# A change to a kernel

A Trainium2 kernel in raw Bass. Each change is traced through the code before it is run; then its result is given, and at the end why.

## The inputs

From the reference program:

~~~python
kernel_name = 'mk_xattn_seq_d2_seqx_r8_737aa5'
~~~

The reference program's inputs, by name, type and shape:

~~~text
x: float32 [16, 128, 256]
ctx_2048: float32 [16, 128, 256]
mask_Bx1xSxS2_ff0: float32 [16, 1, 128, 128]
L0_xattn_Wq: float32 [256, 256]
L0_xattn_bq: float32 [256]
L0_xattn_Wk: float32 [256, 64]
L0_xattn_bk: float32 [64]
L0_xattn_Wv: float32 [256, 64]
L0_xattn_bv: float32 [64]
L0_xattn_Wo: float32 [256, 256]
L0_xattn_bo: float32 [256]
L0_xattn_gamma: float32 [256]
L0_xattn_beta: float32 [256]
L1_xattn_Wq: float32 [256, 256]
L1_xattn_bq: float32 [256]
L1_xattn_Wk: float32 [256, 64]
L1_xattn_bk: float32 [64]
L1_xattn_Wv: float32 [256, 64]
L1_xattn_bv: float32 [64]
L1_xattn_Wo: float32 [256, 256]
L1_xattn_bo: float32 [256]
L1_xattn_gamma: float32 [256]
L1_xattn_beta: float32 [256]
~~~

## The kernel

This version passes the check below.

~~~python
from contextlib import ExitStack
import concourse.bass as bass
import numpy as np
from concourse import mybir
F32 = mybir.dt.float32
BF16 = mybir.dt.bfloat16
I32 = mybir.dt.int32
ALU = mybir.AluOpType
ACT = mybir.ActivationFunctionType
AX = mybir.AxisListType
P = 128
LAYERS, BATCH, L, S, D = 2, 16, 128, 128, 256
HEADS, KV, HD = 32, 8, 8
GROUP = HEADS // KV
KT = D // P
UNITS = LAYERS * BATCH
PARTS = 3
TERM_ROWS = PARTS * PARTS * HD
STACK_ROWS = TERM_ROWS + PARTS
RING = 4
HALF = KV // 2
KVD = KV * HD
SCALE = float(HD) ** -0.5
EPS = 1e-6
TWO_ONES = float(np.array([0x3F803F80], np.uint32).view(np.float32)[0])
LAG = 15
AHEAD = 3
V_AHEAD = 1
X_GROUP = 4
S_BANKS = 3
INPUT_GROUPS = ((0, 1), (1, 2), (2, 4), (4, 8), (8, 12), (12, 16))
MAXT_STEPS, FLIP_STEPS, NORM_STEPS, LN_STEPS = 3, 4, 4, 4
STACK_DMAS = 2
LEAD = KT * D
VW = 4 * HD
def live(u):
    return 0 <= u < UNITS
def place(u):
    return u // BATCH, u % BATCH
def reads_before(u):
    return 6 * min(u, BATCH) + 4 * max(u - BATCH, 0)
def input_group(b):
    return next(n for n, (first, end) in enumerate(INPUT_GROUPS) if first <= b < end)
def need(engine, sem, count):
    if count > 0:
        engine.wait_ge(sem, count)
def cross_attention(nc, x, inputs, mask, lead, w_q1, w_kv, w_o, rows, out):
    with ExitStack() as ctx:
        def sb(name, shape, dt):
            return ctx.enter_context(nc.sbuf_tensor(name, shape, dt))
        def sem(name):
            return ctx.enter_context(nc.semaphore(name))
        def sems(name, count):
            return [sem(f"{name}{n}") for n in range(count)]
        q_scratch = nc.dram_tensor("q_scratch", (UNITS, PARTS, P, KT * L), BF16).ap()
        k_scratch = nc.dram_tensor("k_scratch", (BATCH, LAYERS, HD, PARTS, KV * S), BF16).ap()
        x_sb = sb("x_sb", [P, BATCH, D], F32)
        in_sb = sb("in_sb", [P, BATCH, 2, KT, L], F32)
        mask_sb = sb("mask_sb", [P, BATCH, S], F32)
        lead_sb = sb("lead_sb", [P, LEAD + LAYERS * KT + 1], F32)
        wq1_sb = sb("wq1_sb", [P, LEAD], F32)
        wkv_sb = sb("wkv_sb", [P, KT, 2, LAYERS * KVD], F32)
        wo_sb = sb("wo_sb", [P, LAYERS, KT, D], F32)
        bq_scaled = sb("bq_scaled", [P, LAYERS * KT], F32)
        bv_sb = sb("bv_sb", [P, LAYERS, KVD], F32)
        rows_sb = sb("rows_sb", [P, LAYERS, 3 * D], F32)
        identf = sb("identf", [P, P], F32)
        awake = sb("awake", [P, 4 * P], BF16)
        qT = sb("qT", [P, 2, KT * L], F32)
        kT = sb("kT", [P, 2, S], F32)
        q_rest = sb("q_rest", [P, 2, KT * L], F32)
        k_rest = sb("k_rest", [P, 2, S], F32)
        q_parts = sb("q_parts", [P, 2, PARTS, KT * L], BF16)
        k_parts = sb("k_parts", [P, 2, PARTS, S], BF16)
        q_stack = sb("q_stack", [P, RING, HEADS, L], BF16)
        k_stack = sb("k_stack", [P, RING, KV, S], BF16)
        row_max = sb("row_max", [P, 2, HEADS], F32)
        max_parts = sb("max_parts", [PARTS * HEADS, 2, L], BF16)
        v_ones = sb("v_ones", [P, RING, KV * VW + 2 * HD], F32)
        v_later = sb("v_later", [P, BATCH, KV * VW + 2 * HD], F32)
        probs = sb("probs", [P, 2, KV, GROUP * L], F32)
        o_sb = sb("o_sb", [P, 16 * VW], F32)
        recip = sb("recip", [P, HEADS], F32)
        attn = sb("attn", [P, D], F32)
        attnT = sb("attnT", [P, KT, L], F32)
        x_bo = sb("x_bo", [P, D], F32)
        z = sb("z", [P, D], F32)
        stats = sb("stats", [P, 6], F32)
        mean_var = sb("mean_var", [P, 2], F32)
        var_eps = sb("var_eps", [P, 1], F32)
        minus_half = sb("minus_half", [P, 1], F32)
        rstd = sb("rstd", [P, 1], F32)
        normed = sb("normed", [P, D], F32)
        scaled = sb("scaled", [P, D], F32)
        y = sb("y", [P, 2, D], F32)
        mask_sum = sb("mask_sum", [P, HEADS], F32)
        mask_any = sb("mask_any", [1, 1], F32)
        mask_flag = sb("mask_flag", [1, 1], I32)
        def bank(name):
            return ctx.enter_context(nc.psum_tensor(name, [P, 512], F32))
        s_bank = [bank(f"s_bank{n}") for n in range(S_BANKS)]
        t_bank = [bank("t_bank0"), bank("t_bank1")]
        oT_bank = bank("oT_bank")
        qkv_bank = bank("qkv_bank")
        misc_bank = bank("misc_bank")
        maxT_ps = misc_bank[0:HEADS, 0:L]
        rest_ps = misc_bank[0:HEADS, L:2 * L]
        proj_ps = misc_bank[:, 0:D]
        def project_bank(u):
            return t_bank[u - 1] if u in (1, 2) else qkv_bank
        lead_loaded = sem("lead_loaded")
        wq1_loaded = sem("wq1_loaded")
        wkv_loaded = sem("wkv_loaded")
        bv_loaded = sem("bv_loaded")
        rows_loaded = sem("rows_loaded")
        wo_loaded = sem("wo_loaded")
        masks_loaded = sem("masks_loaded")
        x_loaded = sems("x_loaded", BATCH // X_GROUP)
        inputs_loaded = sems("inputs_loaded", len(INPUT_GROUPS))
        stacks_loaded = sems("stacks_loaded", RING)
        q_stored = sems("q_stored", 2)
        k_stored = sems("k_stored", 2)
        max_rows_loaded = sems("max_rows_loaded", 2)
        y_left = sems("y_left", 2)
        awake_set = sem("awake_set")
        ident_step = sem("ident_step")
        consts_set = sem("consts_set")
        k_padded = sem("k_padded")
        v_padded = sem("v_padded")
        v_later_padded = sem("v_later_padded")
        sum_cleared = sem("sum_cleared")
        bias_scaled = sem("bias_scaled")
        sum_found = sem("sum_found")
        sumT_ready = sem("sumT_ready")
        any_found = sem("any_found")
        flag_ready = sem("flag_ready")
        qkv_projected = sem("qkv_projected")
        qk_read = sem("qk_read")
        q_split = sems("q_split", 2)
        k_split = sems("k_split", 2)
        v_ready = sem("v_ready")
        scores_ready = sem("scores_ready")
        max_done = sem("max_done")
        maxT_ready = sem("maxT_ready")
        max_high = sem("max_high")
        maxT_step = sem("maxT_step")
        scoresT_ready = sem("scoresT_ready")
        exp_done = sem("exp_done")
        oT_ready = sem("oT_ready")
        flip_step = sem("flip_step")
        proj_ready = sem("proj_ready")
        x_bo_ready = sem("x_bo_ready")
        norm_step = sem("norm_step")
        ln_step = sem("ln_step")
        yT_ready = sem("yT_ready")
        yT_copied = sem("yT_copied")
        def split(engine, f, rest, parts, step, done):
            engine.tensor_tensor(rest, f, parts[0], ALU.subtract).then_inc(step, 1)
            engine.tensor_tensor(parts[1], f, parts[0], ALU.subtract).then_inc(step, 1)
            engine.wait_ge(step, done + 2)
            engine.tensor_tensor(parts[2], rest, parts[1], ALU.subtract).then_inc(step, 1)
        def split_qk(engine, u):
            two = u % 2
            need(engine, qk_read, reads_before(u) + 4)
            split(engine, qT[:, two], q_rest[:, two], [q_parts[:, two, n] for n in range(PARTS)],
                  q_split[two], PARTS * (u // 2))
            if u < BATCH:
                need(engine, qk_read, reads_before(u + 1))
                split(engine, kT[:, two], k_rest[:, two], [k_parts[:, two, n] for n in range(PARTS)],
                      k_split[two], PARTS * (u // 2))
        def blocks_of(v):
            return v[:, :, 0:KV * VW].rearrange("p r (h c) -> p r h c", c=VW)
        block = ctx.enter_context(nc.Block())
        rows_d = rows.rearrange("(a n) -> a n", a=LAYERS)
        def load_inputs(engine, group):
            first, end = INPUT_GROUPS[group]
            engine.dma_start(in_sb[:, first:end].rearrange("p b a k l -> p (b a k l)"),
                             inputs[:, first:end].rearrange("p b a k l -> p (b a k l)")).then_inc(inputs_loaded[group], 16)
        @block.sync
        def _(sp):
            sp.dma_start(lead_sb[:], lead).then_inc(lead_loaded, 16)
            sp.dma_start(wkv_sb[:].rearrange("p k a n -> p (k a n)"), w_kv).then_inc(wkv_loaded, 16)
            sp.dma_start(mask_sb[:].rearrange("p b s -> p (b s)"), mask).then_inc(masks_loaded, 16)
            load_inputs(sp, 2)
            def store_parts(u):
                two = u % 2
                sp.wait_ge(q_split[two], PARTS * (u // 2 + 1))
                sp.dma_start(q_scratch[u].rearrange("a p n -> p a n"), q_parts[:, two]).then_inc(q_stored[two], 16)
                if u < BATCH:
                    sp.wait_ge(k_split[two], PARTS * (u // 2 + 1))
                    for part in range(PARTS):
                        sp.dma_start(k_scratch[u, :, :, part].rearrange("a d (h s) -> (a d) h s", h=KV),
                                     k_parts[:, two, part]).then_inc(k_stored[two], 16)
            def load_stacks(u):
                layer, b = place(u)
                slot, two = u % RING, u % 2
                need(sp, scoresT_ready, KV * (u - RING + 1))
                if u < RING:
                    sp.wait_ge(k_padded, 1)
                sp.wait_ge(q_stored[two], 16 * (u // 2 + 1))
                sp.dma_start(q_stack[0:TERM_ROWS, slot].rearrange("p h l -> p (h l)"),
                             q_scratch[u].rearrange("a (d h) n -> (a d) (h n)", d=HD).unsqueeze(1)
                             .broadcast_to([PARTS * HD, PARTS, HEADS * L])).then_inc(stacks_loaded[slot], 16)
                if layer == 0:
                    sp.wait_ge(k_stored[two], 16 * PARTS * (u // 2 + 1))
                sp.dma_start(k_stack[0:TERM_ROWS, slot].rearrange("p h l -> p (h l)"),
                             k_scratch[b, layer].rearrange("d a n -> (d a) n").partition_broadcast(PARTS)
                             ).then_inc(stacks_loaded[slot], 16)
            def load_max_rows(u):
                slot, two = u % RING, u % 2
                need(sp, scoresT_ready, KV * (u - RING + 1))
                sp.wait_ge(maxT_step, MAXT_STEPS * (u + 1))
                sp.dma_start(q_stack[TERM_ROWS:STACK_ROWS, slot], max_parts[:, two]).then_inc(max_rows_loaded[two], 16)
            def store_y(u):
                sp.wait_ge(ln_step, LN_STEPS * (u + 1))
                sp.dma_start(out[u - BATCH], y[:, u % 2]).then_inc(y_left[u % 2], 16)
            for t in range(-AHEAD, UNITS + 5):
                if live(t - 1):
                    load_max_rows(t - 1)
                if BATCH <= t - 4 < UNITS:
                    store_y(t - 4)
                if live(t + 2):
                    load_stacks(t + 2)
                if live(t + AHEAD):
                    store_parts(t + AHEAD)
                if t in (-2, 2, 6):
                    load_inputs(sp, 3 + (t + 2) // 4)
                if t == 0:
                    sp.dma_start(rows_sb[:], rows_d[:, 0:3 * D].partition_broadcast(P)).then_inc(rows_loaded, 16)
                if t > 0 and t % X_GROUP == 1 and t < BATCH:
                    sp.dma_start(x_sb[:, t - 1:t - 1 + X_GROUP],
                                 x[t - 1:t - 1 + X_GROUP].rearrange("b l d -> l b d")).then_inc(x_loaded[t // X_GROUP], 16)
                if t == 1:
                    sp.dma_start(wo_sb[:].rearrange("p a k n -> p (a k n)"), w_o).then_inc(wo_loaded, 16)
                if t == 3:
                    sp.dma_start(wq1_sb[:], w_q1).then_inc(wq1_loaded, 16)
            for two in range(2):
                sp.wait_ge(y_left[two], 16 * BATCH // 2)
                sp.wait_ge(q_stored[two], 16 * UNITS // 2)
                sp.wait_ge(k_stored[two], 16 * PARTS * BATCH // 2)
        @block.gpsimd
        def _(pool):
            nc.gpsimd.memset(awake[:], 0.0).then_inc(awake_set, 1)
            nc.gpsimd.memset(identf[:], 0.0).then_inc(ident_step, 1)
            pool.wait_ge(ident_step, 1)
            nc.gpsimd.affine_select(out=identf[:], in_=identf[:], compare_op=ALU.not_equal, fill=1.0, base=0,
                                    pattern=[[-1, P]], channel_multiplier=1).then_inc(ident_step, 1)
            nc.gpsimd.memset(mask_sum[:], 0.0).then_inc(sum_cleared, 1)
            nc.gpsimd.memset(minus_half[:], -0.5).then_inc(consts_set, 1)
            nc.gpsimd.memset(v_later[:], 0.0).then_inc(v_later_padded, 1)
            pool.wait_ge(v_later_padded, 1)
            nc.gpsimd.memset(blocks_of(v_later)[:, :, :, 3 * HD:4 * HD], 1.0).then_inc(v_later_padded, 1)
            def layer_norm(u):
                layer, b = place(u)
                if u == 0:
                    pool.wait_ge(consts_set, 1)
                done = LN_STEPS * u
                pool.wait_ge(norm_step, NORM_STEPS * (u + 1))
                nc.gpsimd.tensor_tensor(rstd[:], var_eps[:], minus_half[:], ALU.pow).then_inc(ln_step, 1)
                pool.wait_ge(ln_step, done + 1)
                nc.gpsimd.tensor_scalar(normed[:], z[:], mean_var[:, 0:1], rstd[:, 0:1],
                                        ALU.subtract, ALU.mult).then_inc(ln_step, 1)
                pool.wait_ge(ln_step, done + 2)
                nc.gpsimd.tensor_tensor(scaled[:], normed[:], rows_sb[:, layer, D:2 * D], ALU.mult).then_inc(ln_step, 1)
                if layer == 1:
                    need(pool, y_left[u % 2], 16 * ((u - BATCH) // 2))
                pool.wait_ge(ln_step, done + 3)
                nc.gpsimd.tensor_tensor(x_sb[:, b] if layer == 0 else y[:, u % 2], scaled[:],
                                        rows_sb[:, layer, 2 * D:3 * D], ALU.add).then_inc(ln_step, 1)
            def add_bo(u):
                layer, b = place(u)
                if u == 0:
                    pool.wait_ge(rows_loaded, 16)
                if layer == 0 and b % X_GROUP == 0:
                    pool.wait_ge(x_loaded[b // X_GROUP], 16)
                if layer == 1:
                    pool.wait_ge(ln_step, LN_STEPS * (b + 1))
                need(pool, norm_step, NORM_STEPS * (u - 1) + 1)
                nc.gpsimd.tensor_tensor(x_bo[:], x_sb[:, b], rows_sb[:, layer, 0:D], ALU.add).then_inc(x_bo_ready, 1)
            for t in range(-AHEAD, UNITS + 5):
                if live(t - 4):
                    layer_norm(t - 4)
                if live(t - 3):
                    add_bo(t - 3)
                if 2 <= t + AHEAD < UNITS:
                    split_qk(pool, t + AHEAD)
        @block.scalar
        def _(act):
            load_inputs(act, 0)
            load_inputs(act, 1)
            act.dma_start(bv_sb[:], rows_d[:, 3 * D:3 * D + KVD].partition_broadcast(P)).then_inc(bv_loaded, 16)
            def exp(g):
                if not live(g // KV):
                    return
                u, kv = g // KV, g % KV
                act.wait_ge(scoresT_ready, g + 1)
                need(act, oT_ready, 2 * (u - 2) + kv // HALF + 1)
                nc.scalar.activation(probs[:, u % 2, kv], t_bank[kv % 2][:], ACT.Exp).then_inc(exp_done, 1)
            def read_q(u, k):
                layer, two = u // BATCH, u % 2
                if k == 0:
                    act.wait_ge(qkv_projected, u + 1)
                    need(act, q_split[two], PARTS * (u // 2))
                    need(act, q_stored[two], 16 * (u // 2))
                for q in (qT[:, two, k * L:(k + 1) * L], q_parts[:, two, 0, k * L:(k + 1) * L]):
                    nc.scalar.activation(q, project_bank(u)[:, k * L:(k + 1) * L], ACT.Identity,
                                         bias=bq_scaled[:, layer * KT + k:layer * KT + k + 1],
                                         scale=SCALE).then_inc(qk_read, 1)
            def read_k(u):
                two = u % 2
                need(act, k_split[two], PARTS * (u // 2))
                need(act, k_stored[two], 16 * PARTS * (u // 2))
                for k in (kT[:, two], k_parts[:, two, 0]):
                    nc.scalar.activation(k, project_bank(u)[:, D:D + S], ACT.Identity,
                                         bias=lead_sb[:, LEAD + LAYERS * KT:]).then_inc(qk_read, 1)
            def max_first(u):
                act.wait_ge(maxT_ready, u + 1)
                need(act, max_rows_loaded[u % 2], 16 * (u // 2))
                nc.scalar.activation(max_parts[0:HEADS, u % 2], maxT_ps, ACT.Copy).then_inc(max_high, 1)
            def copy_yT(b):
                act.wait_ge(yT_ready, b + 1)
                nc.scalar.activation(in_sb[:, b, 0].rearrange("p k l -> p (k l)"), qkv_bank[:, 0:KT * L],
                                     ACT.Copy).then_inc(yT_copied, 1)
            def sum_mask():
                act.wait_ge(masks_loaded, 16)
                act.wait_ge(sum_cleared, 1)
                nc.scalar.activation(probs[:, 0, 0:KV // 2].rearrange("p h n -> p (h n)"),
                                     mask_sb[:].rearrange("p b s -> p (b s)"), ACT.Abs,
                                     accum_out=mask_sum[:, 0:1]).then_inc(sum_found, 1)
            act.wait_ge(lead_loaded, 16)
            nc.scalar.activation(bq_scaled[:], lead_sb[:, LEAD:LEAD + LAYERS * KT], ACT.Copy,
                                 scale=SCALE).then_inc(bias_scaled, 1)
            act.wait_ge(bias_scaled, 1)
            for t in range(-AHEAD, UNITS + 5):
                g = KV * t - LAG
                exp(g)
                exp(g + 1)
                if live(t - 1):
                    max_first(t - 1)
                exp(g + 2)
                if live(t + AHEAD):
                    read_q(t + AHEAD, 0)
                exp(g + 3)
                if live(t + AHEAD):
                    read_q(t + AHEAD, 1)
                exp(g + 4)
                if t + AHEAD < BATCH:
                    read_k(t + AHEAD)
                if t == -AHEAD:
                    sum_mask()
                    act.wait_ge(sum_found, 1)
                exp(g + 5)
                exp(g + 6)
                exp(g + 7)
                if 0 <= t - 4 < BATCH:
                    copy_yT(t - 4)
        @block.vector
        def _(dve):
            nc.vector.memset(k_stack[64:96].rearrange("p r h l -> p (r h l)").bitcast(F32), TWO_ONES).then_inc(k_padded, 1)
            nc.vector.memset(v_ones[:], 0.0).then_inc(v_padded, 1)
            dve.wait_ge(v_padded, 1)
            nc.vector.memset(blocks_of(v_ones)[:, :, :, 3 * HD:4 * HD], 1.0).then_inc(v_padded, 1)
            def flag():
                dve.wait_ge(sumT_ready, 1)
                nc.vector.tensor_reduce(mask_any[:], misc_bank[0:1, 0:P], AX.X, ALU.max).then_inc(any_found, 1)
                dve.wait_ge(any_found, 1)
                nc.vector.tensor_scalar(mask_flag[:], mask_any[:], 0.0, None, ALU.not_equal).then_inc(flag_ready, 1)
            def maximum(u, kv):
                if not live(u):
                    return
                dve.wait_ge(scores_ready, KV * u + kv + 1)
                if kv == 0:
                    need(dve, maxT_ready, u - 1)
                nc.vector.tensor_reduce(row_max[:, u % 2, GROUP * kv:GROUP * (kv + 1)],
                                        s_bank[(KV * u + kv) % S_BANKS][:].rearrange("p (g s) -> p g s", g=GROUP),
                                        AX.X, ALU.max, negate=True).then_inc(max_done, 1)
            def max_rows(u):
                high, mid, low = (max_parts[HEADS * n:HEADS * (n + 1), u % 2] for n in range(PARTS))
                dve.wait_ge(max_high, u + 1)
                nc.vector.tensor_tensor(mid, maxT_ps, high, ALU.subtract).then_inc(maxT_step, 1)
                nc.vector.tensor_tensor(rest_ps, maxT_ps, high, ALU.subtract).then_inc(maxT_step, 1)
                dve.wait_ge(maxT_step, MAXT_STEPS * u + 2)
                nc.vector.tensor_tensor(low, rest_ps, mid, ALU.subtract).then_inc(maxT_step, 1)
            def blocks(v):
                return v.rearrange("p (b n c) -> p b n c", b=4, n=4)
            def flip_o(u):
                dve.wait_ge(oT_ready, 2 * (u + 1))
                nc.vector.transpose(blocks(o_sb[:]), oT_bank[:].rearrange("p (n b l) -> p b n l", n=4, b=4)
                                    ).then_inc(flip_step, 1)
            def reciprocal(u):
                dve.wait_ge(flip_step, FLIP_STEPS * u + 1)
                o = o_sb[:].rearrange("p (n c) -> p n c", c=2 * HD)
                nc.vector.reciprocal(recip[:], o[:, :, HD]).then_inc(flip_step, 1)
            def normalise(u):
                dve.wait_ge(flip_step, FLIP_STEPS * u + 2)
                o = o_sb[:].rearrange("p (n c) -> p n c", c=2 * HD)
                nc.vector.tensor_tensor(attn[:].rearrange("p (n d) -> p n d", d=HD), o[:, :, 0:HD],
                                        recip[:].unsqueeze(2).broadcast_to([P, HEADS, HD]), ALU.mult).then_inc(flip_step, 1)
            def flip_attn(u):
                dve.wait_ge(flip_step, FLIP_STEPS * u + 3)
                need(dve, proj_ready, u)
                nc.vector.transpose(attnT[:].rearrange("p k (b l) -> p b k l", b=4),
                                    attn[:].rearrange("p (b k c) -> p b k c", b=4, k=KT)).then_inc(flip_step, 1)
            def residual(u):
                dve.wait_ge(proj_ready, u + 1)
                dve.wait_ge(x_bo_ready, u + 1)
                need(dve, ln_step, LN_STEPS * (u - 1) + 2)
                nc.vector.tensor_tensor(z[:], proj_ps, x_bo[:], ALU.add).then_inc(norm_step, 1)
                dve.wait_ge(norm_step, NORM_STEPS * u + 1)
                nc.vector.bn_stats(stats[:], z[:]).then_inc(norm_step, 1)
            def variance(u):
                dve.wait_ge(norm_step, NORM_STEPS * u + 2)
                nc.vector.bn_aggr(mean_var[:], stats[:]).then_inc(norm_step, 1)
                dve.wait_ge(norm_step, NORM_STEPS * u + 3)
                nc.vector.tensor_scalar(var_eps[:], mean_var[:, 1:2], EPS, None, ALU.add).then_inc(norm_step, 1)
            def values(b):
                v_ps = project_bank(b + 2)[:, D + S:D + 2 * S]
                def heads(v):
                    return v.rearrange("p (h d) -> p h d", d=HD)
                if b == 0:
                    dve.wait_ge(bv_loaded, 16)
                    dve.wait_ge(v_padded, 2)
                    dve.wait_ge(v_later_padded, 2)
                dve.wait_ge(qk_read, reads_before(b + 3))
                need(dve, oT_ready, 2 * (b - RING + 1))
                for layer, to in ((0, v_ones[:, b % RING]), (1, v_later[:, b])):
                    nc.vector.tensor_tensor(to[:, 2 * HD:].rearrange("p (h c) -> p h c", c=VW)[:, :, 0:HD],
                                            heads(v_ps[:, layer * KVD:(layer + 1) * KVD]), heads(bv_sb[:, layer]),
                                            ALU.add).then_inc(v_ready, 1)
            for t in range(-AHEAD, UNITS + 5):
                if t == -AHEAD:
                    split_qk(dve, 0)
                    flag()
                if t == -AHEAD + 1:
                    split_qk(dve, 1)
                maximum(t, 0)
                if live(t - 4):
                    variance(t - 4)
                maximum(t, 1)
                if live(t - 3):
                    flip_o(t - 3)
                maximum(t, 2)
                if live(t - 3):
                    reciprocal(t - 3)
                if live(t - 1):
                    max_rows(t - 1)
                maximum(t, 3)
                if live(t - 3):
                    normalise(t - 3)
                maximum(t, 4)
                if live(t - 3):
                    flip_attn(t - 3)
                maximum(t, 5)
                if 0 <= t + V_AHEAD < BATCH:
                    values(t + V_AHEAD)
                maximum(t, 6)
                maximum(t, 7)
                if live(t - 3):
                    residual(t - 3)
        @block.tensor
        def _(pe):
            def scores(u, kv, masked):
                if not live(u):
                    return
                layer, b = place(u)
                slot, n = u % RING, KV * u + kv
                to = s_bank[n % S_BANKS]
                if kv == 0:
                    pe.wait_ge(stacks_loaded[slot], 16 * STACK_DMAS * (u // RING + 1))
                need(pe, max_done, n - S_BANKS + 1)
                for g in range(GROUP):
                    mm = nc.tensor.matmul(to[:, g * S:(g + 1) * S],
                                          q_stack[0:TERM_ROWS, slot, GROUP * kv + g], k_stack[0:TERM_ROWS, slot, kv],
                                          start=(g == 0), stop=(g == GROUP - 1 and not masked), skip_group_check=True)
                if masked:
                    mm = nc.tensor.matmul(to[:].rearrange("p (g s) -> p g s", g=GROUP), identf[:],
                                          mask_sb[:, b:b + 1].broadcast_to([P, GROUP, S]),
                                          start=False, stop=True, skip_group_check=True)
                mm.then_inc(scores_ready, 1)
            def scoresT(g, masked):
                if not live(g // KV):
                    return
                u, kv = g // KV, g % KV
                slot, two = u % RING, u % 2
                if g == 0:
                    pe.wait_ge(qk_read, reads_before(AHEAD))
                    pe.wait_ge(v_ready, 2)
                if kv == 0:
                    pe.wait_ge(max_rows_loaded[two], 16 * (u // 2 + 1))
                need(pe, exp_done, g - 1)
                mm = nc.tensor.matmul(t_bank[kv % 2][:], k_stack[0:STACK_ROWS, slot, kv],
                                      q_stack[0:STACK_ROWS, slot, GROUP * kv:GROUP * (kv + 1)],
                                      start=True, stop=not masked)
                if masked:
                    mm = nc.tensor.matmul(t_bank[kv % 2][:].rearrange("p (g l) -> p g l", g=GROUP),
                                          mask_sb[:, u % BATCH], identf[:].unsqueeze(1).broadcast_to([P, GROUP, L]),
                                          start=False, stop=True)
                mm.then_inc(scoresT_ready, 1)
            def project(u):
                layer, b = place(u)
                to = project_bank(u)
                if u == 0:
                    pe.wait_ge(lead_loaded, 16)
                if u == BATCH:
                    pe.wait_ge(wq1_loaded, 16)
                if u >= AHEAD:
                    pe.wait_ge(qk_read, reads_before(u))
                    need(pe, v_ready, 2 * min(u - 2, BATCH))
                need(pe, yT_copied, min(u - AHEAD - 4, BATCH))
                if layer == 0 and b == INPUT_GROUPS[input_group(b)][0]:
                    pe.wait_ge(inputs_loaded[input_group(b)], 16)
                w = (lead_sb if layer == 0 else wq1_sb)[:, 0:LEAD].rearrange("p (k n) -> p k n", k=KT)
                for n in range(KT):
                    for k in range(KT):
                        mm = nc.tensor.matmul(to[:, n * L:(n + 1) * L], w[:, k, n * P:(n + 1) * P], in_sb[:, b, 0, k],
                                              start=(n == 0 and k == 0), stop=(k == KT - 1), skip_group_check=True)
                if u == 0:
                    pe.wait_ge(wkv_loaded, 16)
                if layer == 0:
                    for k in range(KT):
                        mm = nc.tensor.matmul(to[:, D:D + S], wkv_sb[:, k, 0], in_sb[:, b, 1, k],
                                              start=False, stop=(k == KT - 1), skip_group_check=True)
                if 0 <= u - 2 < BATCH:
                    for k in range(KT):
                        mm = nc.tensor.matmul(to[:, D + S:D + 2 * S], in_sb[:, u - 2, 1, k], wkv_sb[:, k, 1],
                                              start=False, stop=(k == KT - 1), skip_group_check=True)
                mm.then_inc(qkv_projected, 1)
            def transpose_max(u):
                pe.wait_ge(max_done, KV * (u + 1))
                if live(u - 3):
                    pe.wait_ge(norm_step, NORM_STEPS * (u - 3) + 1)
                else:
                    need(pe, maxT_step, MAXT_STEPS * u)
                nc.tensor.transpose(maxT_ps, row_max[:, u % 2], identf[:]).then_inc(maxT_ready, 1)
            def probs_v(u, half):
                layer, b = place(u)
                pe.wait_ge(exp_done, KV * u + HALF * (half + 1))
                if half == 0:
                    need(pe, flip_step, FLIP_STEPS * (u - 1) + 1)
                    pe.wait_ge(v_ready, 2 * min(u + 1, BATCH))
                for odd in range(2):
                    for j in range(HALF):
                        kv = half * HALF + j
                        first = kv * VW + 2 * HD * (1 - odd)
                        v = v_ones[:, b % RING, first:first + VW] if layer == 0 else v_later[:, b, first:first + VW]
                        mm = nc.tensor.matmul(
                            oT_bank[32 * j:32 * (j + 1), half * 2 * L:(half + 1) * 2 * L].rearrange("p (a l) -> p a l", a=2), v,
                            probs[:, u % 2, kv].rearrange("p (a c l) -> p c a l", a=2, c=2)[:, odd],
                            start=(odd == 0), stop=(odd == 1), skip_group_check=True)
                mm.then_inc(oT_ready, 1)
            def project_out(u, t):
                layer = u // BATCH
                pe.wait_ge(flip_step, FLIP_STEPS * (u + 1))
                if u == 0:
                    pe.wait_ge(wo_loaded, 16)
                if live(t - 1):
                    pe.wait_ge(maxT_step, MAXT_STEPS * t)
                else:
                    need(pe, norm_step, NORM_STEPS * (u - 1) + 1)
                for k in range(KT):
                    mm = nc.tensor.matmul(proj_ps, attnT[:, k], wo_sb[:, layer, k], start=(k == 0), stop=(k == KT - 1))
                mm.then_inc(proj_ready, 1)
            def transpose_y(b, t):
                pe.wait_ge(ln_step, LN_STEPS * (b + 1))
                need(pe, qk_read, reads_before(min(t + AHEAD + 1, UNITS)))
                need(pe, v_ready, 2 * min(t + AHEAD - 1, BATCH))
                for k in range(KT):
                    mm = nc.tensor.transpose(qkv_bank[:, k * L:(k + 1) * L], x_sb[:, b, k * P:(k + 1) * P], identf[:])
                mm.then_inc(yT_ready, 1)
            def phase(t, masked):
                g = KV * t - LAG
                scores(t, 0, masked)
                scoresT(g, masked)
                if live(t - 3):
                    probs_v(t - 3, 1)
                scores(t, 1, masked)
                scoresT(g + 1, masked)
                if live(t - 1):
                    transpose_max(t - 1)
                scores(t, 2, masked)
                scoresT(g + 2, masked)
                if live(t + AHEAD):
                    project(t + AHEAD)
                scores(t, 3, masked)
                scoresT(g + 3, masked)
                scores(t, 4, masked)
                scoresT(g + 4, masked)
                if live(t - 2):
                    probs_v(t - 2, 0)
                scores(t, 5, masked)
                scoresT(g + 5, masked)
                scores(t, 6, masked)
                scoresT(g + 6, masked)
                if live(t - 3):
                    project_out(t - 3, t)
                scores(t, 7, masked)
                scoresT(g + 7, masked)
                if 0 <= t - 4 < BATCH:
                    transpose_y(t - 4, t)
            pe.wait_ge(awake_set, 1)
            for n in range(9):
                nc.tensor.matmul(s_bank[n % 2][:], awake[:, 0:P], awake[:], start=True, stop=True)
            project(0)
            project(1)
            pe.wait_ge(ident_step, 2)
            pe.wait_ge(sum_found, 1)
            nc.tensor.transpose(misc_bank[0:HEADS, 0:P], mask_sum[:], identf[:]).then_inc(sumT_ready, 1)
            project(2)
            pe.wait_ge(flag_ready, 1)
            any_mask = pe.value_load(mask_flag[0:1, 0:1])
            with pe.If(any_mask):
                for t in range(UNITS + 4):
                    phase(t, True)
            with pe.Else():
                for t in range(UNITS + 4):
                    phase(t, False)
def kernel(**inputs):
    import concourse.bacc as bacc
    from concourse.bass_utils import run_bass_kernel_spmd
    def both(name):
        return [np.asarray(inputs[f"L{n}_xattn_{name}"]) for n in range(LAYERS)]
    def by_partition(w):
        return w.reshape(KT, P, -1).transpose(1, 0, 2).reshape(P, -1)
    q_order = np.arange(D).reshape(HEADS // 2, 2, HD).transpose(1, 2, 0).reshape(-1)
    k_order = np.arange(KVD).reshape(KV, HD).T.reshape(-1)
    x, context = np.asarray(inputs["x"]), np.asarray(inputs["ctx_2048"])
    w_q = [by_partition(w[:, q_order]) for w in both("Wq")]
    b_q = [b[q_order].reshape(KT, P).T for b in both("bq")]
    b_k = np.concatenate([b[k_order] for b in both("bk")])[:, None]
    transposed = np.stack([x, context]).transpose(3, 1, 0, 2).reshape(KT, P, BATCH, 2, L)
    arrays = {
        "x": x,
        "inputs": transposed.transpose(1, 2, 3, 0, 4),
        "mask": np.asarray(inputs["mask_Bx1xSxS2_ff0"])[:, 0].transpose(1, 0, 2).reshape(L, BATCH * S),
        "lead": np.concatenate([w_q[0], *b_q, b_k], axis=1),
        "w_q1": w_q[1],
        "w_kv": by_partition(np.concatenate([w[:, k_order] for w in both("Wk")] + both("Wv"), axis=1)),
        "w_o": np.concatenate([by_partition(w) for w in both("Wo")], axis=1),
        "rows": np.stack([np.concatenate(r) for r in zip(both("bo"), both("gamma"), both("beta"), both("bv"))]),
    }
    arrays["rows"] = arrays["rows"].reshape(-1)
    nc = bacc.Bacc("TRN2", target_bir_lowering=False, num_devices=1)
    arrays = {name: np.ascontiguousarray(a) for name, a in arrays.items()}
    args = [nc.dram_tensor(name, a.shape, mybir.dt.from_np(a.dtype), kind="ExternalInput").ap()
            for name, a in arrays.items()]
    result = nc.dram_tensor("result", (BATCH, L, D), F32, kind="ExternalOutput").ap()
    cross_attention(nc, *args, result)
    done = run_bass_kernel_spmd(nc, [arrays], core_ids=[0])
    return done.results[0]["result"]
~~~

## The check

Each version is built for the chip and then run in the instruction-level simulator with its race detector on. The run must end, and the outputs must be finite and agree with the reference within bounds. A version can fail by a data race, a semaphore race, a deadlock, NaN or inf, wrong values, a read of memory that it has not written, or a refusal by the build. The simulator fills memory that was never written with NaN and refuses most reads of bytes that still belong to an earlier tile.

## Change 1, to the kernel above

~~~diff
--- before.py
+++ after.py
@@ -24,13 +24,14 @@
 EPS = 1e-6
 TWO_ONES = float(np.array([0x3F803F80], np.uint32).view(np.float32)[0])
 LAG = 15
-AHEAD = 3
+AHEAD = 4
 V_AHEAD = 1
-X_GROUP = 4
+V_BEHIND = AHEAD - V_AHEAD
+X_GROUP = 2
 S_BANKS = 3
-INPUT_GROUPS = ((0, 1), (1, 2), (2, 4), (4, 8), (8, 12), (12, 16))
 MAXT_STEPS, FLIP_STEPS, NORM_STEPS, LN_STEPS = 3, 4, 4, 4
 STACK_DMAS = 2
+EARLY = 3
 LEAD = KT * D
 VW = 4 * HD
 def live(u):
@@ -39,8 +40,6 @@
     return u // BATCH, u % BATCH
 def reads_before(u):
     return 6 * min(u, BATCH) + 4 * max(u - BATCH, 0)
-def input_group(b):
-    return next(n for n, (first, end) in enumerate(INPUT_GROUPS) if first <= b < end)
 def need(engine, sem, count):
     if count > 0:
         engine.wait_ge(sem, count)
@@ -107,17 +106,18 @@
         rest_ps = misc_bank[0:HEADS, L:2 * L]
         proj_ps = misc_bank[:, 0:D]
         def project_bank(u):
-            return t_bank[u - 1] if u in (1, 2) else qkv_bank
+            return {1: t_bank[0], 2: t_bank[1], 3: oT_bank}.get(u, qkv_bank)
         lead_loaded = sem("lead_loaded")
         wq1_loaded = sem("wq1_loaded")
         wkv_loaded = sem("wkv_loaded")
         bv_loaded = sem("bv_loaded")
-        rows_loaded = sem("rows_loaded")
-        wo_loaded = sem("wo_loaded")
+        rows_loaded = sems("rows_loaded", LAYERS)
+        wo_loaded = sems("wo_loaded", LAYERS)
         masks_loaded = sem("masks_loaded")
         x_loaded = sems("x_loaded", BATCH // X_GROUP)
-        inputs_loaded = sems("inputs_loaded", len(INPUT_GROUPS))
+        inputs_loaded = sems("inputs_loaded", BATCH)
         stacks_loaded = sems("stacks_loaded", RING)
+        first_loaded = sems("first_loaded", EARLY)
         q_stored = sems("q_stored", 2)
         k_stored = sems("k_stored", 2)
         max_rows_loaded = sems("max_rows_loaded", 2)
@@ -172,16 +172,32 @@
             return v[:, :, 0:KV * VW].rearrange("p r (h c) -> p r h c", c=VW)
         block = ctx.enter_context(nc.Block())
         rows_d = rows.rearrange("(a n) -> a n", a=LAYERS)
-        def load_inputs(engine, group):
-            first, end = INPUT_GROUPS[group]
-            engine.dma_start(in_sb[:, first:end].rearrange("p b a k l -> p (b a k l)"),
-                             inputs[:, first:end].rearrange("p b a k l -> p (b a k l)")).then_inc(inputs_loaded[group], 16)
+        def load_inputs(engine, b):
+            engine.dma_start(in_sb[:, b].rearrange("p a k l -> p (a k l)"),
+                             inputs[:, b].rearrange("p a k l -> p (a k l)")).then_inc(inputs_loaded[b], 16)
+        def load_stacks(engine, u):
+            layer, b = place(u)
+            slot, two = u % RING, u % 2
+            loaded = first_loaded[u] if u < EARLY else stacks_loaded[slot]
+            need(engine, scoresT_ready, KV * (u - RING + 1))
+            if u < RING:
+                engine.wait_ge(k_padded, 1)
+            engine.wait_ge(q_stored[two], 16 * (u // 2 + 1))
+            engine.dma_start(q_stack[0:TERM_ROWS, slot].rearrange("p h l -> p (h l)"),
+                             q_scratch[u].rearrange("a (d h) n -> (a d) (h n)", d=HD).unsqueeze(1)
+                             .broadcast_to([PARTS * HD, PARTS, HEADS * L])).then_inc(loaded, 16)
+            if layer == 0:
+                engine.wait_ge(k_stored[two], 16 * PARTS * (u // 2 + 1))
+            engine.dma_start(k_stack[0:TERM_ROWS, slot].rearrange("p h l -> p (h l)"),
+                             k_scratch[b, layer].rearrange("d a n -> (d a) n").partition_broadcast(PARTS)
+                             ).then_inc(loaded, 16)
         @block.sync
         def _(sp):
             sp.dma_start(lead_sb[:], lead).then_inc(lead_loaded, 16)
             sp.dma_start(wkv_sb[:].rearrange("p k a n -> p (k a n)"), w_kv).then_inc(wkv_loaded, 16)
             sp.dma_start(mask_sb[:].rearrange("p b s -> p (b s)"), mask).then_inc(masks_loaded, 16)
             load_inputs(sp, 2)
+            load_inputs(sp, 3)
             def store_parts(u):
                 two = u % 2
                 sp.wait_ge(q_split[two], PARTS * (u // 2 + 1))
@@ -191,21 +207,6 @@
                     for part in range(PARTS):
                         sp.dma_start(k_scratch[u, :, :, part].rearrange("a d (h s) -> (a d) h s", h=KV),
                                      k_parts[:, two, part]).then_inc(k_stored[two], 16)
-            def load_stacks(u):
-                layer, b = place(u)
-                slot, two = u % RING, u % 2
-                need(sp, scoresT_ready, KV * (u - RING + 1))
-                if u < RING:
-                    sp.wait_ge(k_padded, 1)
-                sp.wait_ge(q_stored[two], 16 * (u // 2 + 1))
-                sp.dma_start(q_stack[0:TERM_ROWS, slot].rearrange("p h l -> p (h l)"),
-                             q_scratch[u].rearrange("a (d h) n -> (a d) (h n)", d=HD).unsqueeze(1)
-                             .broadcast_to([PARTS * HD, PARTS, HEADS * L])).then_inc(stacks_loaded[slot], 16)
-                if layer == 0:
-                    sp.wait_ge(k_stored[two], 16 * PARTS * (u // 2 + 1))
-                sp.dma_start(k_stack[0:TERM_ROWS, slot].rearrange("p h l -> p (h l)"),
-                             k_scratch[b, layer].rearrange("d a n -> (d a) n").partition_broadcast(PARTS)
-                             ).then_inc(stacks_loaded[slot], 16)
             def load_max_rows(u):
                 slot, two = u % RING, u % 2
                 need(sp, scoresT_ready, KV * (u - RING + 1))
@@ -219,21 +220,11 @@
                     load_max_rows(t - 1)
                 if BATCH <= t - 4 < UNITS:
                     store_y(t - 4)
-                if live(t + 2):
-                    load_stacks(t + 2)
-                if live(t + AHEAD):
-                    store_parts(t + AHEAD)
-                if t in (-2, 2, 6):
-                    load_inputs(sp, 3 + (t + 2) // 4)
-                if t == 0:
-                    sp.dma_start(rows_sb[:], rows_d[:, 0:3 * D].partition_broadcast(P)).then_inc(rows_loaded, 16)
-                if t > 0 and t % X_GROUP == 1 and t < BATCH:
-                    sp.dma_start(x_sb[:, t - 1:t - 1 + X_GROUP],
-                                 x[t - 1:t - 1 + X_GROUP].rearrange("b l d -> l b d")).then_inc(x_loaded[t // X_GROUP], 16)
-                if t == 1:
-                    sp.dma_start(wo_sb[:].rearrange("p a k n -> p (a k n)"), w_o).then_inc(wo_loaded, 16)
-                if t == 3:
-                    sp.dma_start(wq1_sb[:], w_q1).then_inc(wq1_loaded, 16)
+                u = t + AHEAD if t + AHEAD < EARLY else t + AHEAD - 1
+                if t + AHEAD != EARLY and live(u):
+                    store_parts(u)
+                if EARLY <= t + 2 < UNITS:
+                    load_stacks(sp, t + 2)
             for two in range(2):
                 sp.wait_ge(y_left[two], 16 * BATCH // 2)
                 sp.wait_ge(q_stored[two], 16 * UNITS // 2)
@@ -269,8 +260,8 @@
                                         rows_sb[:, layer, 2 * D:3 * D], ALU.add).then_inc(ln_step, 1)
             def add_bo(u):
                 layer, b = place(u)
-                if u == 0:
-                    pool.wait_ge(rows_loaded, 16)
+                if b == 0:
+                    pool.wait_ge(rows_loaded[layer], 16)
                 if layer == 0 and b % X_GROUP == 0:
                     pool.wait_ge(x_loaded[b // X_GROUP], 16)
                 if layer == 1:
@@ -327,6 +318,22 @@
                 nc.scalar.activation(probs[:, 0, 0:KV // 2].rearrange("p h n -> p (h n)"),
                                      mask_sb[:].rearrange("p b s -> p (b s)"), ACT.Abs,
                                      accum_out=mask_sum[:, 0:1]).then_inc(sum_found, 1)
+            def load_later(t):
+                if AHEAD <= t + AHEAD < BATCH:
+                    load_inputs(act, t + AHEAD) if t > 0 else None
+                if t in (1, 8):
+                    layer = t // 8
+                    act.dma_start(rows_sb[:, layer],
+                                  rows_d[layer:layer + 1, 0:3 * D].partition_broadcast(P)).then_inc(rows_loaded[layer], 16)
+                if 0 < t < BATCH and t % X_GROUP == 1:
+                    act.dma_start(x_sb[:, t - 1:t - 1 + X_GROUP],
+                                  x[t - 1:t - 1 + X_GROUP].rearrange("b l d -> l b d")).then_inc(x_loaded[t // X_GROUP], 16)
+                if t in (2, 10):
+                    layer = t // 10
+                    act.dma_start(wo_sb[:, layer].rearrange("p k n -> p (k n)"),
+                                  w_o[:, layer * LEAD:(layer + 1) * LEAD]).then_inc(wo_loaded[layer], 16)
+                if t == 9:
+                    act.dma_start(wq1_sb[:], w_q1).then_inc(wq1_loaded, 16)
             act.wait_ge(lead_loaded, 16)
             nc.scalar.activation(bq_scaled[:], lead_sb[:, LEAD:LEAD + LAYERS * KT], ACT.Copy,
                                  scale=SCALE).then_inc(bias_scaled, 1)
@@ -354,6 +361,12 @@
                 exp(g + 7)
                 if 0 <= t - 4 < BATCH:
                     copy_yT(t - 4)
+                u = t + AHEAD - 1
+                if 0 <= u < EARLY - 1:
+                    load_stacks(act, u)
+                if t == 0:
+                    load_stacks(act, EARLY - 1)
+                load_later(t)
         @block.vector
         def _(dve):
             nc.vector.memset(k_stack[64:96].rearrange("p r h l -> p (r h l)").bitcast(F32), TWO_ONES).then_inc(k_padded, 1)
@@ -414,14 +427,14 @@
                 dve.wait_ge(norm_step, NORM_STEPS * u + 3)
                 nc.vector.tensor_scalar(var_eps[:], mean_var[:, 1:2], EPS, None, ALU.add).then_inc(norm_step, 1)
             def values(b):
-                v_ps = project_bank(b + 2)[:, D + S:D + 2 * S]
+                v_ps = project_bank(b + V_BEHIND)[:, D + S:D + 2 * S]
                 def heads(v):
                     return v.rearrange("p (h d) -> p h d", d=HD)
                 if b == 0:
                     dve.wait_ge(bv_loaded, 16)
                     dve.wait_ge(v_padded, 2)
                     dve.wait_ge(v_later_padded, 2)
-                dve.wait_ge(qk_read, reads_before(b + 3))
+                dve.wait_ge(qk_read, reads_before(b + V_BEHIND + 1))
                 need(dve, oT_ready, 2 * (b - RING + 1))
                 for layer, to in ((0, v_ones[:, b % RING]), (1, v_later[:, b])):
                     nc.vector.tensor_tensor(to[:, 2 * HD:].rearrange("p (h c) -> p h c", c=VW)[:, :, 0:HD],
@@ -466,7 +479,10 @@
                 slot, n = u % RING, KV * u + kv
                 to = s_bank[n % S_BANKS]
                 if kv == 0:
-                    pe.wait_ge(stacks_loaded[slot], 16 * STACK_DMAS * (u // RING + 1))
+                    if u < EARLY:
+                        pe.wait_ge(first_loaded[u], 16 * STACK_DMAS)
+                    else:
+                        pe.wait_ge(stacks_loaded[slot], 16 * STACK_DMAS * (u // RING + (slot >= EARLY)))
                 need(pe, max_done, n - S_BANKS + 1)
                 for g in range(GROUP):
                     mm = nc.tensor.matmul(to[:, g * S:(g + 1) * S],
@@ -483,8 +499,7 @@
                 u, kv = g // KV, g % KV
                 slot, two = u % RING, u % 2
                 if g == 0:
-                    pe.wait_ge(qk_read, reads_before(AHEAD))
-                    pe.wait_ge(v_ready, 2)
+                    pe.wait_ge(qk_read, reads_before(AHEAD - 1))
                 if kv == 0:
                     pe.wait_ge(max_rows_loaded[two], 16 * (u // 2 + 1))
                 need(pe, exp_done, g - 1)
@@ -505,10 +520,10 @@
                     pe.wait_ge(wq1_loaded, 16)
                 if u >= AHEAD:
                     pe.wait_ge(qk_read, reads_before(u))
-                    need(pe, v_ready, 2 * min(u - 2, BATCH))
+                    need(pe, v_ready, 2 * min(u - V_BEHIND, BATCH))
                 need(pe, yT_copied, min(u - AHEAD - 4, BATCH))
-                if layer == 0 and b == INPUT_GROUPS[input_group(b)][0]:
-                    pe.wait_ge(inputs_loaded[input_group(b)], 16)
+                if layer == 0:
+                    pe.wait_ge(inputs_loaded[b], 16)
                 w = (lead_sb if layer == 0 else wq1_sb)[:, 0:LEAD].rearrange("p (k n) -> p k n", k=KT)
                 for n in range(KT):
                     for k in range(KT):
@@ -520,9 +535,9 @@
                     for k in range(KT):
                         mm = nc.tensor.matmul(to[:, D:D + S], wkv_sb[:, k, 0], in_sb[:, b, 1, k],
                                               start=False, stop=(k == KT - 1), skip_group_check=True)
-                if 0 <= u - 2 < BATCH:
+                if 0 <= u - V_BEHIND < BATCH:
                     for k in range(KT):
-                        mm = nc.tensor.matmul(to[:, D + S:D + 2 * S], in_sb[:, u - 2, 1, k], wkv_sb[:, k, 1],
+                        mm = nc.tensor.matmul(to[:, D + S:D + 2 * S], in_sb[:, u - V_BEHIND, 1, k], wkv_sb[:, k, 1],
                                               start=False, stop=(k == KT - 1), skip_group_check=True)
                 mm.then_inc(qkv_projected, 1)
             def transpose_max(u):
@@ -535,6 +550,8 @@
             def probs_v(u, half):
                 layer, b = place(u)
                 pe.wait_ge(exp_done, KV * u + HALF * (half + 1))
+                if u == 0:
+                    pe.wait_ge(qk_read, reads_before(AHEAD))
                 if half == 0:
                     need(pe, flip_step, FLIP_STEPS * (u - 1) + 1)
                     pe.wait_ge(v_ready, 2 * min(u + 1, BATCH))
@@ -551,8 +568,8 @@
             def project_out(u, t):
                 layer = u // BATCH
                 pe.wait_ge(flip_step, FLIP_STEPS * (u + 1))
-                if u == 0:
-                    pe.wait_ge(wo_loaded, 16)
+                if u % BATCH == 0:
+                    pe.wait_ge(wo_loaded[layer], 16)
                 if live(t - 1):
                     pe.wait_ge(maxT_step, MAXT_STEPS * t)
                 else:
@@ -563,7 +580,7 @@
             def transpose_y(b, t):
                 pe.wait_ge(ln_step, LN_STEPS * (b + 1))
                 need(pe, qk_read, reads_before(min(t + AHEAD + 1, UNITS)))
-                need(pe, v_ready, 2 * min(t + AHEAD - 1, BATCH))
+                need(pe, v_ready, 2 * min(t + V_AHEAD + 1, BATCH))
                 for k in range(KT):
                     mm = nc.tensor.transpose(qkv_bank[:, k * L:(k + 1) * L], x_sb[:, b, k * P:(k + 1) * P], identf[:])
                 mm.then_inc(yT_ready, 1)
@@ -606,6 +623,7 @@
             pe.wait_ge(sum_found, 1)
             nc.tensor.transpose(misc_bank[0:HEADS, 0:P], mask_sum[:], identf[:]).then_inc(sumT_ready, 1)
             project(2)
+            project(3)
             pe.wait_ge(flag_ready, 1)
             any_mask = pe.value_load(mask_flag[0:1, 0:1])
             with pe.If(any_mask):
~~~

### Trace

1. The hunks, in order.
 - Constants: `AHEAD = 4`, `V_BEHIND = 3`, `X_GROUP = 2`, `EARLY = 3`. `INPUT_GROUPS` and `input_group` go.
 - `project_bank`: unit 3 goes to `oT_bank`.
 - Semaphores: `rows_loaded` x2, `wo_loaded` x2, `x_loaded` x8, `inputs_loaded` x16, new `first_loaded` x3.
 - `load_inputs(engine, b)` loads one batch. `load_stacks` takes an engine, and its semaphore is `first_loaded[u]` for u < 3.
 - SP: issues inputs 2 and 3. Its loop has a shifted `store_parts` and `load_stacks` from u = 3. The other loads leave.
 - Pool: `rows_loaded[layer]`.
 - ACT: `load_later(t)` and `load_stacks` for u = 0, 1, 2.
 - DVE: `values` uses `V_BEHIND`.
 - PE: the waits in `scores`, `scoresT`, `project`, `probs_v`, `project_out` and `transpose_y`, and `project(3)` in the prologue.

2. Banks. `project(1)` and `project(2)` write `t_bank[0]` and `t_bank[1]`. Their V index u - 3 is negative, so they hold no V. `scoresT(0)` waits `qk_read` >= `reads_before(3)` = 18, which covers the ACT reads of units 0 to 2, so dropping the `v_ready` wait leaves no reader. `project(3)` puts Q, K and V(0) in `oT_bank`. `probs_v(0, 0)` waits `qk_read` >= 24 and `v_ready` >= 2. Both readers are finished by then.

3. The accumulate bits in `oT_bank`: only the first matmul of `project(3)` has start, and it covers 128 partitions. The Trainium skill states that such a start clears the bits of the whole 2 KiB bank over the quadrants written, so the K and V regions overwrite first. This closes.

4. V pacing. `values(b)` runs at DVE t = b - 1, reads `project_bank(b + 3)` and waits `reads_before(b + 4)`, that is, after unit b + 3. `project(u)` overwrites V(u - 4) and waits `v_ready` >= 2(u - 3), which is the count after `values(u - 4)`. Middle: u = 10 needs 14, after V(6). Last V: `project(18)` carries V(15). `transpose_y` at t needs 2(t + 2), after V(t + 1), which `project(t + 4)` wrote. The counts agree.

5. Stack semaphores. u = 0, 1, 2 each wait 32 on their own `first_loaded`. u = 3 (slot 3): 32 * (0 + 1) = 32. u = 4 (slot 0): 32 * 1 = 32. u = 7: 64. u = 31 (slot 3): 32 * (7 + 1) = 256, and slot 3 receives u = 3, 7, ..., 31, eight loads of 32. These match.

6. SP stores. t = -4, -3, -2 store 0, 1, 2; t = -1 is skipped; t = 0 stores 3; t = 1 stores 4; t = 28 stores 31. Each store precedes its `load_stacks`: at t = 1, `load_stacks(sp, 3)` follows the store of t = 0.

7. Can the `q_stored[0]` >= 32 wait in `load_stacks(act, 2)` be met by the store of unit 4? SP reaches `store_parts(4)` at t = 1, after `load_max_rows(0)`. That needs `max_first(0)` from ACT at t = 1, which comes after this load. The earlier 32 are also awaited by `read_q(4)`. No ambiguity.

8. New DMA shapes. `rows_sb[:, layer]` is [128, 768], while the source after `partition_broadcast(P)` would be [128, 1, 768]. Is that refused? The passing code has `q_stack[TERM_ROWS:STACK_ROWS, slot]`, [3, 32, 128], filled from `max_parts[:, two]`, [96, 128], so the builder can take unequal shapes of equal element count. `w_o[:, layer * LEAD:...]` is 512 columns of 1024, matching `wo_sb[:, layer]`. `x_loaded[t // 2]` at t = 1, 3, ..., 15 gives indices 0 to 7.

9. Inputs, one by one. `project(u)` for layer 0 now has `pe.wait_ge(inputs_loaded[b], 16)` for every b from 0 to 15. The issuers are:
 - ACT prologue: `load_inputs(act, 0)`, `load_inputs(act, 1)`.
 - SP prologue: 2 and 3.
 - `load_later`: `if AHEAD <= t + AHEAD < BATCH: load_inputs(act, t + AHEAD) if t > 0 else None`. t = 0 gives `None`; t = 1 gives 5; t = 11 gives 15.
 Who loads batch 4? The SP line `if t in (-2, 2, 6)` is removed, and Pool, DVE and PE issue no input load. Nothing increments `inputs_loaded[4]`.

10. Follow it. The PE prologue runs `project(0)` to `project(3)` on inputs 0 to 3. Phase 0 starts: `scores(0, 0)` has `first_loaded[0]` from ACT at t = -3. `scores(0, 1)` and `scores(0, 2)` use free banks. Then `project(4)` waits `qk_read` >= 24, met by ACT at t = -1, and `v_ready` >= 2, met by `values(0)`. Next it waits `inputs_loaded[4]` >= 16, which stays at 0. PE stops for ever.

11. The others behind it: ACT at t = 0 calls `read_q(4, 0)`, which waits `qkv_projected` >= 5 while the count is 4. DVE at t = 0 passes `maximum(0, 2)` and blocks at `maximum(0, 3)` on `scores_ready` >= 4. SP stores unit 3, then at t = 1 waits `maxT_step` >= 3. Pool stops in `split_qk(4)` on `qk_read`. Every engine is waiting.

12. Would batch 5 fare better? `load_inputs(act, 5)` is issued at the end of ACT's t = 1, but `read_q(5, 0)` in the same trip waits `qkv_projected` >= 6. `project(5)` produces that and first waits `inputs_loaded[5]`. That is a cycle: ACT waits for PE, and PE waits for a DMA further down ACT's own queue. The same holds for t = 1 to 11. It is a second hang behind the first.

13. Does anything fail earlier? ACT's startup waits are checked. At t = -3 it needs the stores of unit 0, from DVE `split_qk(0)`, whose reads ACT did at t = -4. At t = -2 it needs `split_qk(1)`, after `flag`, after `sum_mask` at ACT t = -4. Both are met. Semaphores grow by 19, under the 256 on the core, of which some are reserved. No SBUF tensor grows.

14. Weighing: the missing load of batch 4 is certain on every schedule, in either branch of the `If`, and is met in phase 0. The batch 5 cycle ranks behind it. No race or bad read was found before that point, so the forecast is a hang with PE in `project(4)`.

Verdict before the run: it deadlocks (chance of passing: 2 in 100).

### Result

The version deadlocked.

~~~text
DeadlockException: Deadlock detected!
simulate(): machine quiescent with 64 timeline(s) still parked — deadlock:
  core 0 I-1097: parked on SemWait { wait: SyncWait { sync_type: semaphore, id: 160, ant_name: Some("qkv_projected"), wait_mode: sem_ge_imm, wait_value: Some(5), wait_reg: None }, receive_overhead_ns: 4 }
  core 0 I-2289: parked on SemWait { wait: SyncWait { sync_type: semaphore, id: 167, ant_name: Some("scores_ready"), wait_mode: sem_ge_imm, wait_value: Some(4), wait_reg: None }, receive_overhead_ns: 7 }
  core 0 I-478: parked on SemWait { wait: SyncWait { sync_type: semaphore, id: 161, ant_name: Some("qk_read"), wait_mode: sem_ge_imm, wait_value: Some(28), wait_reg: None }, receive_overhead_ns: 35 }
[cut]
~~~

## Trying a fix

Steps 9 to 12 found this fault. `qkv_projected` 5 fits ACT's `read_q(4, 0)`, `scores_ready` 4 fits DVE's `maximum(0, 3)`, and `qk_read` 28 fits Pool's `split_qk(4)`. PE's likely line is cut. Batch 4 needs a load, and batches 5 to 15 need theirs one trip earlier.

~~~diff
--- before.py
+++ after.py
@@ -320,6 +320,6 @@
                                      accum_out=mask_sum[:, 0:1]).then_inc(sum_found, 1)
             def load_later(t):
-                if AHEAD <= t + AHEAD < BATCH:
-                    load_inputs(act, t + AHEAD) if t > 0 else None
+                if AHEAD <= t + AHEAD + 1 < BATCH:
+                    load_inputs(act, t + AHEAD + 1)
                 if t in (1, 8):
                     layer = t // 8
~~~

Trips -1 to 10 issue batches 4 to 15 once each, at the end of the ACT trip before `read_q` of that batch, so `project` no longer depends on a DMA behind ACT's own wait. Each batch has its own region of `in_sb`, and `copy_yT` of it comes later. The new risk is what the hang hid: the shifted stores, the V counts and the later loads. Recounted, their waits are met, so a pass is likely. Chance of passing: 88 in 100.

The patched version passed the check.

The pass confirms that batch 4 needed an issuer and that the shifted stores, V counts and later loads complete in the simulator; the patched version was not run on a chip. The batch 5 cycle rests on the code, since no run loaded batch 4 and left batches 5 to 15 in their old trips. The patch cures the fault and gives up no part of the change. SP's loop, which loaded the groups before, is another place for these loads.

## Why change 1 failed

The rule comes from the code: a wait needs an increment whose issue does not depend on that wait having passed. Before the change, SP loaded batches 4 to 15 in three groups, at t = -2, 2 and 6, so every batch had an issuer and none of those loads stood in ACT's queue behind `read_q`. The Trainium skill's page on debugging hangs lists unsatisfiable semaphore waits as a cause of hangs, so a chip would hang too (not run).

The trace in hindsight. The forecast was right, and by the real cause. Step 9 decided it by listing the issuers of every batch and finding none for batch 4, and step 11 placed the waits of the other four engines, three of which appear in the printed messages.

Step 12's second fault, batch 5 loaded behind ACT's wait for `project(5)`, is absent from the patched version, which issues that load at t = 0. No run showed that fault by itself. Step 8 inferred from an existing DMA that the builder can take unequal shapes of equal count. The failing version already reached the simulator with those loads, and the patched version passes with them, which settles that doubt. Its pass also agrees with the counts of steps 4 to 7.

To carry over. When a grouped load is split into one load and one semaphore per batch, list the issuer of every index, above all at the seam between prologue and loop. Then check that each load stands in its queue ahead of any wait of that queue that depends on it.
